# A change to a kernel

A Trainium2 kernel in Tile. Each change is traced through the code before it is run; then its result is given, and at the end why.

## The inputs

From the reference program:

~~~python
kernel_name = 'mk_xattn_ffn_d2_seqx_r4_23f0f0'
~~~

The reference program's inputs, by name, type and shape:

~~~text
x: float32 [2, 1024, 256]
ctx_1024: float32 [2, 64, 256]
L0_xattn_Wq: float32 [256, 512]
L0_xattn_Wk: float32 [256, 512]
L0_xattn_Wv: float32 [256, 512]
L0_xattn_Wo: float32 [512, 256]
L0_xattn_bo: float32 [256]
L0_ffn_W1: float32 [8, 1024, 256]
L0_ffn_b1: float32 [8, 1024]
L0_ffn_W2: float32 [8, 256, 1024]
L0_ffn_b2: float32 [8, 256]
L1_xattn_Wq: float32 [256, 256]
L1_xattn_Wk: float32 [256, 256]
L1_xattn_Wv: float32 [256, 256]
L1_xattn_Wo: float32 [256, 256]
L1_ffn_gamma_x: float32 [256]
L1_ffn_gamma_slot: float32 [256]
L1_ffn_slot_embeds: float32 [8, 128, 256]
L1_ffn_w1: float32 [256, 1024]
L1_ffn_w2: float32 [1024, 256]
~~~

## The kernel

This version passes the check below. Parts that the changes do not touch are left out, as marked.

~~~python
from contextlib import ExitStack
import concourse.bass as bass
import concourse.tile as tile
from concourse import mybir
from concourse.bass import ds, ts
from concourse.masks import make_identity
from concourse._compat import with_exitstack
FP = mybir.dt.float32
AF = mybir.ActivationFunctionType
ALU = mybir.AluOpType
AX = mybir.AxisListType
PSUM = bass.MemoryType.PSUM
P = 128
B = 2
S = 1024
D = 256
DC = D // P
NK = 64
QT = 4
QN = QT * P
NQ = B * S // QN
LN_EPS = 1e-5
RMS_EPS = 1e-12
BIG = 3.4028234e38
H0, DH0, WIN, KJ = 8, 64, 4, 16
C0 = H0 * DH0 // P
NBW = B * WIN
NG, FF = 8, 1024
OC = FF // P
GN = B * S // NG
H1, DH1 = 16, 16
C1 = H1 * DH1 // P
NPR = 4
NSLOT = 1024
EC = NSLOT // P
ST = S // P
XW = D + 2
SQ = 32
R4 = P // SQ
@with_exitstack
def tile_kernel(
# ... lines 42 to 55 left out
    w1_in: bass.AP,
    slots_in: bass.AP,
    m12_in: bass.AP,
    out: bass.AP,
):
    nc = tc.nc
    const = ctx.enter_context(tc.tile_pool(name="const", bufs=1))
    stat = ctx.enter_context(tc.tile_pool(name="stat", bufs=4))
    ps = [
        ctx.enter_context(tc.tile_pool(name=f"ps_{i}", bufs=4, space=PSUM)) for i in range(2)
    ]
    def bank(name, side=0):
        return ps[side].tile([P, 512], FP, tag="bank", name=name)
    ident = const.tile([P, P], FP, name="ident")
    make_identity(nc, ident)
    ones = const.tile([P, P], FP, name="ones")
    nc.gpsimd.memset(ones, 1.0)
    zero = const.tile([P, 1], FP, name="zero")
    nc.gpsimd.memset(zero, 0.0)
    p_half = const.tile([P, QT], FP, name="p_half")
    nc.gpsimd.memset(p_half, 0.5)
    m_half = const.tile([P, QT], FP, name="m_half")
    nc.gpsimd.memset(m_half, -0.5)
    xq = [const.tile([P, QT, D], FP, name=f"x{q}") for q in range(NQ)]
    gx = const.tile([P, DC], FP, name="gx")
    parity = const.tile([P, 2], FP, name="parity")
    nc.vector.tensor_reduce(
        parity,
        ident.rearrange("p (hp e d) -> p e hp d", e=2, d=DH1),
        AX.XY,
        ALU.add,
    )
    seT = const.tile([P, 2, DC, 512], FP, tag="seT", name="seT")
    def moments(xt, name):
        st = stat.tile([P, QT, 6], FP, tag="bn" + name[0], name=f"bn_{name}")
        mv = stat.tile([P, QT, 2], FP, tag="mv" + name[0], name=f"mv_{name}")
        for t in range(QT):
            nc.vector.bn_stats(st[:, t, :], xt[:, t, :])
            nc.vector.bn_aggr(mv[:, t, :], st[:, t, :])
        rstd = stat.tile([P, QT], FP, tag="rstd" + name[0], name=f"rstd_{name}")
        nc.gpsimd.tensor_scalar(rstd, mv[:, :, 1], LN_EPS, None, ALU.add)
        nc.gpsimd.tensor_tensor(rstd, rstd, m_half, ALU.pow)
        return mv, rstd
    def transposed(src, dst, name, side=0):
        for c in range(DC):
            pt = bank(f"pt_{name}_{c}", side)
            for t in range(QT):
                nc.tensor.transpose(pt[:, ts(t, P)], src[:, t, ts(c, P)], ident)
            nc.any.tensor_copy(dst[:, c, :], pt)
    def turned(src, dst, tr, late=False):
        for t in range(QT):
            turn = nc.vector.transpose(
                tr[:, :, :, t, :].rearrange("p r c n -> p c r n"),
                src[:, t, 0:D].rearrange("p (c r n) -> p c r n", c=DC, r=R4),
            )
            if late:
                tc.keep_in_program_order(turn)
        to = dst.rearrange("p c (t i n) -> p (c t) i n", t=QT, i=R4)
        for i in range(R4):
            for r in range(R4):
                nc.sync.dma_start(
                    out=to[ts(r, SQ), :, i, :],
                    in_=tr[ts(i, SQ), r].rearrange("p c t n -> p (c t) n"),
                )
    outr = out.rearrange("(q t p) d -> q p t d", t=QT, p=P)
    QB = NQ // B
    keep, pools = {}, {}
    def open_pool(name, **kw):
        pools[name] = ctx.enter_context(
            tc.tile_pool(name=name, bufs=1, reuse_waits="tile", **kw)
        )
        return pools[name]
    def open_keep(b):
        keep[b] = open_pool(f"keep_{b}", side=("left", "right")[b])
    xhs, xhTs = {}, {}
    lgs = [[None] * ST for _ in range(B)]
    ecs = {}
    rmaxs, zcs, mTs, mbs = {}, {}, {}, {}
    def copy(engine, dst, src):
        if engine == 0:
            nc.scalar.copy(dst, src)
        else:
            nc.vector.tensor_copy(dst, src)
    stats = {}
    def token_stats(q):
        mv, rstd = moments(xq[q], f"m_{q}")
        f = stat.tile([P, QT], FP, tag="f", name=f"f_{q}")
        nc.gpsimd.tensor_tensor(f, mv[:, :, 1], p_half, ALU.pow)
        stats[q] = mv, rstd, f
    def norm_tokens(q):
        if q not in stats:
            token_stats(q)
        mv, rstd, f = stats[q]
        tc.keep_in_program_order(
            nc.vector.tensor_scalar(f, f, float(D) ** 0.5, None, ALU.mult)
        )
        nc.vector.tensor_tensor(f, f, rstd, ALU.mult)
        nc.vector.tensor_scalar(f, f, RMS_EPS, None, ALU.max)
        nc.vector.reciprocal(f, f)
        nc.vector.tensor_tensor(f, f, rstd, ALU.mult)
        nc.vector.tensor_scalar(f, f, float(D) ** 0.5, None, ALU.mult)
        xh = keep[q // QB].tile([P, QT, XW], FP, tag=f"xh_{q % QB}", name=f"xh_{q}")
        nc.gpsimd.memset(xh[:, :, D:XW], 1.0)
        for t in range(QT):
            nc.vector.tensor_scalar(
                xh[:, t, 0:D], xq[q][:, t, :], mv[:, t, 0:1], f[:, t : t + 1],
                ALU.subtract, ALU.mult,
            )
        xhs[q] = xh
    def turn_tokens(q):
        xhT = pools["mw"].tile([P, DC, QN], FP, tag="xhT", name=f"xhT_{q}", bufs=3)
        tr = pools["mw"].tile([P, R4, DC, QT, SQ], FP, tag="tr", name=f"tr_m_{q}", bufs=2)
        turned(xhs[q], xhT, tr)
        xhTs[q] = xhT
    def logits(b, s):
        q, t = b * QB + s // QT, s % QT
        if s == 0:
            zcs[b] = stat.tile([P, ST], FP, tag="zc", name=f"zc_{b}")
            rmaxs[b] = pools["md"].tile([P, NSLOT], FP, tag="rmax", name=f"rmax_{b}")
        lg = keep[b].tile([P, NSLOT], FP, tag=f"lg_{s}", name=f"lg_{b}_{s}")
        lgs[b][s] = lg
        nm = stat.tile([P, 2], FP, tag="nm", name=f"nm_{b}_{s}")
        for n in range(NSLOT // 512):
            pl = bank(f"pl_{b}_{s}_{n}", 0)
            for dc in range(DC):
                nc.tensor.matmul(
                    pl,
                    lhsT=xhTs[q][:, dc, ts(t, P)],
                    rhs=seT[:, n, dc, :],
                    start=(dc == 0),
                    stop=(dc == DC - 1),
                )
            nc.vector.tensor_tensor_reduce(
                lg[:, ts(n, 512)], pl, zero.to_broadcast([P, 512]), -1.0,
                BIG if n == 0 else nm[:, 0:1], ALU.add, ALU.min, nm[:, n : n + 1],
            )
            rm = rmaxs[b][:, ts(n, 512)]
            if s == 1:
                nc.vector.scalar_tensor_tensor(
                    rm, lgs[b][0][:, ts(n, 512)], -1.0, pl, ALU.mult, ALU.max
                )
            elif s > 1:
                nc.vector.tensor_tensor(rm, rm, pl, ALU.max)
        if t == 0:
            ecs[q] = keep[b].tile([P, 2, QT, 512], FP, tag=f"ec_{q % QB}", name=f"ec_{q}")
        nc.scalar.activation(
            ecs[q][:, :, t, :],
            lg.rearrange("p (h n) -> p h n", h=2),
            AF.Exp,
            bias=nm[:, 1:2],
            scale=-1.0,
            accum_out=zcs[b][:, s : s + 1],
        )
    trs = {}
    def turn(q, h, late=False):
        if q < QB:
            tr = pools["m12"].tile(
                [P, R4, EC // 2, QT, SQ], FP, tag="tr", name=f"tr_{q}_{h}", bufs=2
            )
        else:
            if h == 0:
                trs[q] = keep[0].tile(
                    [P, 2, R4, EC // 2, QT, SQ], FP, tag=f"ec_{q % QB}", name=f"tr_{q}"
                )
            tr = trs[q][:, h]
        half = ecs[q][:, h]
        for t in range(QT):
            ins = nc.vector.transpose(
                tr[:, :, :, t, :].rearrange("p r c n -> p c r n"),
                half[:, t, :].rearrange("p (c r n) -> p c r n", c=EC // 2, r=R4),
            )
            if late:
                tc.keep_in_program_order(ins)
        to = half.rearrange("p a b -> p (a b)").rearrange("p (k i n) -> p k i n", i=R4, n=SQ)
        for i in range(R4):
            for r in range(R4):
                nc.sync.dma_start(
                    out=to[ts(r, SQ), :, i, :],
                    in_=tr[ts(i, SQ), r].rearrange("p c t n -> p (c t) n"),
                )
    def largest(b):
        mT = stat.tile([P, EC], FP, tag="mT", name=f"mT_{b}")
        for h in range(EC // 4):
            pm = bank(f"pm_{b}_{h}", 1)
            for c in range(4):
                nc.tensor.transpose(pm[:, ts(c, P)], rmaxs[b][:, ts(4 * h + c, P)], ident)
            nc.vector.tensor_reduce(
                mT[:, ts(h, 4)], pm.rearrange("p (c n) -> p c n", c=4), AX.X, ALU.max
            )
        dg = pools["mw"].tile([P, EC, P], FP, tag="dg", name=f"dg_{b}")
        nc.vector.tensor_tensor(
            dg,
            ident.unsqueeze(1).to_broadcast([P, EC, P]),
            mT.unsqueeze(2).to_broadcast([P, EC, P]),
            ALU.mult,
        )
        mTs[b] = dg
    def spread(b):
        dgf = mTs[b].rearrange("p c n -> p (c n)")
        mb = pools["md"].tile([P, NSLOT], FP, tag="mb", name=f"mb_{b}")
        for n in range(NSLOT // 512):
            pb = bank(f"pb_{b}_{n}", 1)
            nc.tensor.matmul(pb, lhsT=ones, rhs=dgf[:, ts(n, 512)], start=True, stop=True)
            copy(n, mb[:, ts(n, 512)], pb)
        mbs[b] = mb
    def less(b, s):
        nc.gpsimd.tensor_tensor(lgs[b][s], lgs[b][s], mbs[b], ALU.add)
    def dispatch(b, s):
        nc.scalar.activation(lgs[b][s], lgs[b][s], AF.Exp, scale=-1.0)
    slTs, prs, pts, sls, hss, m12s = {}, {}, {}, {}, {}, []
    def gather(b, c):
        pz = bank(f"psl_{b}_{c}", 0)
        for s in range(ST):
            nc.tensor.matmul(
                pz[:, 0:XW],
                lhsT=lgs[b][s][:, ts(c, P)],
                rhs=xhs[b * QB + s // QT][:, s % QT, :],
                start=(s == 0),
                stop=(s == ST - 1),
            )
        rz = stat.tile([P, 1], FP, tag="rz", name=f"rz_{b}_{c}")
        nc.vector.reciprocal(rz, pz[:, D : D + 1])
        sl = pools["m12"].tile([P, D], FP, tag="sl", name=f"sl_{b}_{c}", bufs=2)
        nc.vector.tensor_scalar(sl, pz[:, 0:D], rz, None, ALU.mult)
        sls[c] = sl
    def turn_slots(b, c):
        if c % 2 == 0:
            pts[c // 2] = bank(f"pst_{b}_{c // 2}", 1)
        pt = pts[c // 2]
        for dc in range(DC):
            nc.tensor.transpose(
                pt[:, ds(dc * 2 * P + (c % 2) * P, P)], sls[c][:, ts(dc, P)], ident
            )
        if c % 2 and c < EC - 1:
            for dc in range(DC):
                slots_out(b, c // 2, dc)
    def slots_out(b, c2, dc):
        nc.vector.tensor_scalar(
            slTs[b][:, dc, ts(c2, 2 * P)], pts[c2][:, ts(dc, 2 * P)], gx[:, dc : dc + 1],
            None, ALU.mult,
        )
    lefts, rights = [], {}
    def sum_weights():
        m1s = m12s[0]
        a11, a12 = m1s[:, 0, 0:512], m1s[:, 1, 0:512]
        a21, a22 = m1s[:, 0, 512:], m1s[:, 1, 512:]
        st = const.tile([P, DC, NSLOT], FP, tag="seT", name="m1_sums")
        s1, s2, s4 = st[:, 0, 0:512], st[:, 0, 512:], st[:, 1, 0:512]
        nc.gpsimd.tensor_tensor(s1, a21, a22, ALU.add)
        nc.gpsimd.tensor_tensor(a21, a11, a21, ALU.subtract)
        nc.gpsimd.tensor_tensor(s2, s1, a11, ALU.subtract)
        nc.gpsimd.tensor_tensor(s4, a12, s2, ALU.subtract)
        lefts.extend([a11, a12, s4, a22, s1, s2, a21])
    def sum_slots(b):
        x = slTs[b]
        b11, b12, b21, b22 = x[:, 0, 0:512], x[:, 0, 512:], x[:, 1, 0:512], x[:, 1, 512:]
        t0, t1_ = (
            keep[b].tile([P, QT, XW], FP, tag=f"xh_{i}", name=f"sl_sums_{b}_{i}").rearrange(
# ... lines 314 to 317 left out
        t1, t2, t4 = t0[:, 0:512], t0[:, 512:1024], t1_[:, 0:512]
        slots_out(b, EC // 2 - 1, 0)
        nc.vector.tensor_tensor(t1, b12, b11, ALU.subtract)
        slots_out(b, EC // 2 - 1, 1)
        nc.vector.tensor_tensor(t2, b22, t1, ALU.subtract)
        nc.vector.tensor_tensor(b12, b22, b12, ALU.subtract)
        nc.vector.tensor_tensor(t4, b21, t2, ALU.subtract)
        rights[b] = [b11, b21, b22, t4, t1, t2, b12]
    def hidden(b):
        def alone(i, j):
            to = bank(f"pmh_{b}_{j}_{i}", nb[0] % 2)
            nb[0] += 1
            nc.tensor.matmul(
                to,
                lhsT=lefts[i][:, ts(j, P)],
                rhs=slTs[b][:, i, 0:512] if i < 2 else rights[b][i],
                start=True,
                stop=True,
            )
            return to
        def gelu(h):
            nc.scalar.activation(h, h, AF.Gelu)
        NU = OC // 2
        p1s = [alone(0, 0)]
        turn_slots(b, EC - 1)
        p1s.append(alone(0, 1))
        p2 = alone(1, 0)
        sum_slots(b)
        hs = {}
        def begin(j):
            for g in range(2):
                for u in range(2):
                    fc = j + u * NU
                    if fc % 2 == 0:
                        hss[b, g, fc // 2] = keep[b].tile(
                            [P, 2, 512], FP, tag=f"lg_{4 * g + fc // 2}", name=f"mh_{b}_{g}_{fc}"
                        )
            hs[j] = [
                hss[b, g, (j + u * NU) // 2][:, j % 2, :] for g in range(2) for u in range(2)
            ]
            nc.scalar.copy(hs[j][0], p1s[j])
# ... lines 359 to 384 left out
    def next_bank(name):
        nb[0] += 1
        return bank(name, nb[0] % 2)
    def rows(to, left, right, m, steps=range(QT)):
        for k in steps:
            nc.tensor.matmul(
                to,
                lhsT=left(k, m),
                rhs=right[:, k, :],
                start=(k == 0),
                stop=(k == QT - 1),
            )
    ADD, SUB = ALU.add, ALU.subtract
    def tt(dst, x, y, op):
        nc.vector.tensor_tensor(dst, x, y, op)
    def sums(dst, x, y, op):
        for i in range(2):
            tt(dst[i], x[i], y[i], op)
    def by_tile(t):
        return t.rearrange("p (k d) -> p k d", k=QT)
    def sum_rights(m, t1, t2, t4, late=False):
        (b11, b12), (b21, b22) = m
        first = nc.vector.tensor_tensor(t1, b12, b11, SUB)
        if late:
            tc.keep_in_program_order(first)
        tt(t2, b22, t1, SUB)
        tt(t4, b21, t2, SUB)
        tt(b12, b22, b12, SUB)
    m2t = []
    def processed(b):
        m2s = m12s[1]
        right = [[m2s[:, ts(u, QT), ts(d, P)] for d in range(2)] for u in range(2)]
        if b == 0:
            t0, t1_ = (
                keep[0].tile([P, QT, XW], FP, tag=f"xh_{i}", name=f"m2_sums_{i}").rearrange(
# ... lines 420 to 426 left out
        for g in range(2):
            prs[b, g] = pools["md"].tile(
                [P, EC // 2, D], FP, tag=("rmax", "mb")[g], name=f"pr_{b}_{g}"
            )
            pr.append([prs[b, g][:, :, ts(d, P)] for d in range(2)])
# ... lines 432 to 434 left out
        def of(a):
            return lambda k, m: a[k // 2][:, k % 2, ts(m, P)]
        def prod(i, a, w):
            to = next_bank(f"pp_{b}_{i}")
            for m in range(QT):
                rows(to[:, ts(m, P)], of(a), w, m)
            return to
        p2, p1 = next_bank(f"pp_{b}_2"), next_bank(f"pp_{b}_1")
        w2, w1 = right[1][0], right[0][0]
# ... lines 444 to 451 left out
        if b == 0:
            sum_rights(right, t1, t2, t4, True)
            turn(1, 1)
        else:
# ... lines 456 to 475 left out
    def pieces(b):
        def halved(q, h):
            e = ecs[q][:, h].rearrange("p t n -> p (t n)")
            return e[:, 0:NSLOT], e[:, NSLOT:]
        def spare(i, name):
            return [
                keep[0].tile([P, NSLOT], FP, tag=f"lg_{i + j}", name=f"{name}_{j}")
                for j in range(2)
            ]
# ... lines 485 to 491 left out
    def first_sums(b):
        a11, _, a21, a22, s3 = lefts_c[b][:5]
        sums(s3, a11, a21, SUB)
        sums(a21, a21, a22, ADD)
    def combined(b):
        def kept(i, name):
            return keep[b].tile([P, 2, 512], FP, tag=f"lg_{i}", name=f"{name}_{b}")
# ... lines 499 to 505 left out
        def of(a):
            v = [i.rearrange("p (c t n) -> p c t n", c=2, t=QT) for i in a]
            return lambda k, m: v[k // 2][:, k % 2, m, :]
        def prod(i, a, w):
            to = next_bank(f"pc_{b}_{i}")
            for m in range(QT):
                rows(to[:, ts(m, P)], of(a), w, m)
            return by_tile(to)
        def add(g, d, src):
            for t in range(QT):
                add_tile(g, d, t, src[:, t, :])
        def add_tile(g, d, t, src):
            s = g * QT + t
            xt = xq[b * QB + g][:, t, :].rearrange("p (d n) -> p d n", d=2)[:, d, :]
            nc.vector.scalar_tensor_tensor(
                xt,
                src.unsqueeze(1).to_broadcast([P, d.stop - d.start, P]),
                zcs[b][:, s : s + 1],
                xt,
                ALU.mult,
                ALU.add,
            )
        def store(g, t):
            nc.sync.dma_start(
                out=outr[b * QB + g][:, t, :], in_=xq[b * QB + g][:, t, :]
            )
        lo, hi, both = slice(0, 1), slice(1, 2), slice(0, 2)
# ... lines 533 to 546 left out
        add(1, lo, p4)
        p7 = prod(7, s3, right[0][1])
        tt(u3, u3, p7, ADD)
        if b == 0:
            sums(s4, a12, s2, SUB)
        p6 = prod(6, s2, t2)
        tt(u3, u3, p6, ADD)
        add(1, both, u3)
        add(0, hi, p6)
        p5 = prod(5, a21, t1)
        add(1, hi, p5)
        for t in range(QT):
            store(1, t)
        add(0, hi, p5)
        for t in range(QT):
            p3 = next_bank(f"pc_{b}_3_{t}")[:, 0:P]
            rows(p3, of(s4), right[1][1], t)
            add_tile(0, hi, t, p3)
            store(0, t)
    with (
        tc.tile_pool(name="w1p", bufs=1, side="right") as w1p,
        tc.tile_pool(name="ln", bufs=2, side="right") as lnp,
    ):
        w1s = w1p.tile([P, 4, DC, D], FP, name="w1s")
        wk1s, wv1s, wq1s, wo1s = (w1s[:, i] for i in range(4))
        se = w1p.tile([P, EC, D], FP, name="se")
        ggb = w1p.tile([P, 2, D], FP, name="ggb")
        NCT, NPE = DC * 2 * B * NK, DC * NK
        fr = w1p.tile([P, NCT + NPE + NG * OC], FP, name="fr")
        ctxd = fr[:, 0:NCT].rearrange("p (c b e s) -> p c b e s", c=DC, b=B, e=2)
        pes = fr[:, NCT : NCT + NPE].rearrange("p (c s) -> p c s", c=DC)
        b1s = fr[:, NCT + NPE :].rearrange("p (g c) -> p g c", g=NG)
        def layernorm(xt, name, side=0):
            mv, rstd = moments(xt, name)
            hn = lnp.tile([P, QT, D], FP, tag="hn", name=f"hn_{name}")
            for t in range(QT):
                nc.vector.tensor_scalar(
                    hn[:, t, :], xt[:, t, :], mv[:, t, 0:1], rstd[:, t : t + 1],
                    ALU.subtract, ALU.mult,
                )
            hT = lnp.tile([P, DC, QN], FP, tag="hT", name=f"hT_{name}")
            transposed(hn, hT, name, side)
            return hT
        wide = ExitStack()
        wff = wide.enter_context(tc.tile_pool(name="wff", bufs=3))
        ffc = wide.enter_context(tc.tile_pool(name="ffc", bufs=1))
        weights = {}
        def load_group(g, parts=(OC,)):
            wg = wff.tile([P, OC, 2, D], FP, tag="wg", name=f"wg_{g}")
            i = 0
            for n in parts:
                nc.sync.dma_start(out=wg[:, i : i + n], in_=wff_in[g, :, i : i + n])
                i += n
            weights[g] = wg[:, :, 0, :], wg[:, :, 1, :]
        b2z = ffc.tile([P, NG, D], FP, name="b2z")
        bo_bc = ffc.tile([P, D], FP, name="bo_bc")
        mts, bss = [], []
        def product(g):
            if g not in weights:
                load_group(g)
            w1g, w2g = weights[g]
            pm = bank(f"pmt_{g}", 1)
            for oc in range(OC):
                for hc in range(DC):
                    nc.tensor.matmul(
                        pm[:, ts(hc, D)],
                        lhsT=w1g[:, oc, ts(hc, P)],
                        rhs=w2g[:, oc, :],
                        start=(oc == 0 and hc == 0),
                        stop=(oc == OC - 1 and hc == DC - 1),
                    )
            mt = ffc.tile([P, DC, D], FP, name=f"mt_{g}")
            nc.any.tensor_copy(mt, pm.rearrange("p (c n) -> p c n", c=DC))
            mts.append(mt)
        def bias_rows(g):
            acc = b2z[:, g, :]
            if g < 2:
                pp = bank(f"pp0_{g}", 1)
                for oc in range(OC):
                    j = oc % 4
                    nc.tensor.matmul(
                        pp[ds(32 * j, 32), 0:D],
                        lhsT=b1s[:, g, oc : oc + 1].to_broadcast([P, 32]),
                        rhs=weights[g][1][:, oc, :],
                        start=(oc < 4),
                        stop=(oc >= 4),
                    )
                nc.vector.scalar_tensor_tensor(
                    acc, pp[:, 0:D], 1.0 / 32.0, acc, ALU.mult, ALU.add
                )
                return
            for oc in range(OC):
                nc.vector.scalar_tensor_tensor(
                    acc, weights[g][1][:, oc, :], b1s[:, g, oc : oc + 1], acc, ALU.mult, ALU.add
                )
        def bias(g):
            pb = bank(f"pbs_{g}", 1)
            nc.tensor.matmul(pb[:, 0:D], lhsT=ones, rhs=b2z[:, g, :], start=True, stop=True)
            bs = ffc.tile([P, D], FP, name=f"bs_{g}")
            nc.any.tensor_copy(bs, pb[:, 0:D])
            bss.append(bs)
        hTfs = {}
        def norm_ff(q, side=0):
            hTfs[q] = layernorm(xq[q], f"f0_{q}", side)
        def feed_forward(q, side=0):
            for i in range(QN // GN):
                g = q * (QN // GN) + i
                xg = xq[q][:, ts(i, 2), :]
                nc.gpsimd.tensor_tensor(
                    xg, xg, bss[g].unsqueeze(1).to_broadcast([P, 2, D]), ALU.add
                )
                po = bank(f"po_{g}", side)
                for t in range(2):
                    for dc in range(DC):
# ... lines 661 to 670 left out
        def load_layer1():
            nc.sync.dma_start(out=w1s, in_=w1_in)
            nc.sync.dma_start(out=se, in_=slots_in)
            nc.sync.dma_start(out=gx, in_=gx_in)
            nc.sync.dma_start(out=ggb, in_=gammas.partition_broadcast(P))
        with tc.tile_pool(name="p0", bufs=1) as p0, tc.tile_pool(name="a0", bufs=2) as a0:
            wk0s = p0.tile([P, DC, H0 * DH0], FP, name="wk0s")
            wv0s = p0.tile([P, DC, H0 * DH0], FP, name="wv0s")
            wq0s = p0.tile([P, C0, D], FP, name="wq0s")
            wo0s = p0.tile([P, C0, D], FP, name="wo0s")
            xTs = {}
            def load_quad(q):
                xTs[q] = p0.tile([P, DC, QN], FP, tag="xT", name=f"xT{q}", bufs=3)
                nc.sync.dma_start(out=xTs[q], in_=xT[q])
                nc.sync.dma_start(out=xq[q], in_=x[q])
            nc.gpsimd.memset(b2z, 0.0)
            load_group(0, (1, 1, 2, 2, 2))
# ... lines 688 to 690 left out
            ):
                nc.sync.dma_start(out=t_, in_=s_)
            load_quad(0)
            load_group(1, (4, 4))
# ... lines 695 to 700 left out
            hcT = p0.tile([P, DC, B, NK], FP, name="hcT")
# ... lines 702 to 707 left out
            wqm = p0.tile([P, C0], FP, name="wqm")
# ... lines 709 to 714 left out
            kT = p0.tile([P, C0, P], FP, name="kT")
            vblk = p0.tile([P, C0, NBW, 2, KJ], FP, name="vblk")
# ... lines 717 to 748 left out
            wk = p0.tile([P, DC, NBW, H0 * KJ], FP, name="wk")
            for dc in range(DC):
                pws = [bank(f"pwk_{dc}_{e}") for e in range(2)]
                for c in range(C0):
                    for e in range(2):
                        r = slice(e * DH0, (e + 1) * DH0)
                        nc.tensor.matmul(
                            pws[e][:, ts(c, P)],
                            lhsT=wq0s[r, c, ts(dc, P)],
                            rhs=kT[r, c, :],
                            start=True,
                            stop=True,
                        )
                wkv = wk[:, dc].rearrange("p w (c e j) -> p e c w j", e=2, c=C0)
# ... lines 763 to 766 left out
            vw = p0.tile([P, NBW, D], FP, name="vw")
            for g in range(NBW // 2):
                pw = bank(f"pvw_{g}")
                for i in range(2):
                    for c in range(C0):
                        nc.tensor.matmul(
                            pw[ds(32 * c, 32), ts(i, D)],
                            lhsT=vblk[:, c, 2 * g + i].rearrange("p e j -> p (e j)"),
                            rhs=wo0s[:, c, :],
                            start=True,
                            stop=True,
                        )
                nc.vector.tensor_tensor(
# ... lines 780 to 785 left out
            def weigh(q):
                _, rstd = moments(xq[q], f"a0_{q}")
                psc = bank(f"psc_{q}")
                for t in range(QT):
# ... lines 790 to 797 left out
                NGR = QT * H0
                pscv = psc.rearrange("p (g j) -> p g j", j=KJ)
                mx = stat.tile([P, NGR], FP, tag="mx", name=f"mx_{q}")
                nc.vector.tensor_reduce(mx, pscv, AX.X, ALU.max)
                e_t = a0.tile([P, NGR, KJ], FP, tag="e_t", name=f"e_{q}")
# ... lines 803 to 808 left out
                sm = stat.tile([P, NGR], FP, tag="sm", name=f"sm_{q}")
                nc.vector.tensor_reduce(sm, e_t, AX.X, ALU.add)
                nc.vector.reciprocal(sm, sm)
                at = a0.tile([P, NGR, KJ], FP, tag="at", name=f"at_{q}")
# ... lines 813 to 816 left out
            def attend(q):
# ... lines 818 to 821 left out
                atT = a0.tile([P, QN], FP, tag="atT", name=f"atT_{q}")
                nc.scalar.copy(atT, pat)
                for i in range(2):
                    po = bank(f"po0_{q}_{i}")
                    for k in range(2):
                        t = 2 * i + k
                        nc.tensor.matmul(
                            po[:, ts(k, D)],
                            lhsT=atT[:, ts(t, P)],
                            rhs=vw[:, (q * QT + t) // 2, :],
                            start=True,
                            stop=True,
                        )
                    xi = xq[q][:, ts(i, 2), :]
                    nc.vector.tensor_tensor(
                        xi, xi, po.rearrange("p (t d) -> p t d", t=2), ALU.add
# ... lines 838 to 868 left out
        norm_ff(2)
        bias(5)
        bias_rows(6)
        feed_forward(2)
        bias(6)
        with (
            tc.tile_pool(name="a1c", bufs=1, side="right") as a1c,
            tc.tile_pool(name="a1", bufs=2, side="right") as a1,
        ):
            sn = a1c.tile([P, EC], FP, name="sn")
            gg = ggb[:, 0, :]
            def slot_norms():
                sq = a1c.tile([P, D], FP, name="sq")
                p_half8 = a1c.tile([P, EC], FP, name="p_half8")
                nc.gpsimd.memset(p_half8, 0.5)
                for c in range(EC):
                    nc.scalar.activation(
                        sq, se[:, c, :], AF.Square, accum_out=sn[:, c : c + 1]
                    )
                nc.gpsimd.tensor_tensor(sn, sn, p_half8, ALU.pow)
                nc.vector.tensor_scalar(sn, sn, RMS_EPS, None, ALU.max)
                nc.vector.reciprocal(sn, sn)
                nc.vector.tensor_scalar(sn, sn, float(D) ** 0.5, None, ALU.mult)
                nc.vector.tensor_tensor(gg, gg, ggb[:, 1, :], ALU.mult)
            def turn_slot_rows(h):
                for c in range(h * QT, (h + 1) * QT):
                    tc.keep_in_program_order(
                        nc.vector.scalar_tensor_tensor(
                            se[:, c, :], se[:, c, :], sn[:, c : c + 1], gg, ALU.mult, ALU.mult
                        )
                    )
                tr = lnp.tile([P, R4, DC, QT, SQ], FP, tag="tr", name=f"tr_se_{h}")
                turned(se[:, ts(h, QT), :], seT[:, h], tr, late=True)
            kblk = a1c.tile([P, C1, B, 2, NK], FP, name="kblk")
            pk = bank("pk1", 1)
            for c in range(C1):
                for dc in range(DC):
                    nc.tensor.matmul(
                        pk[:, ts(c, P)],
                        lhsT=wk1s[:, dc, ts(c, P)],
                        rhs=ctxd[:, dc, :, 0, :],
                        start=(dc == 0),
                        stop=(dc == DC - 1),
                    )
            for c in range(C1):
                for e in range(2):
                    nc.scalar.activation(
                        kblk[:, c, :, e, :],
                        pk[:, ts(c, P)].rearrange("p (b s) -> p b s", b=B),
                        AF.Copy,
                        scale=parity[:, e : e + 1],
                    )
            vblk1 = a1c.tile([P, B, H1 // 2, 2, DH1], FP, name="vblk1")
            nc.gpsimd.memset(vblk1, 0.0)
            pv = bank("pv1", 1)
            for b in range(B):
                for dc in range(DC):
                    nc.tensor.matmul(
                        pv[:, ts(b, D)],
                        lhsT=ctxd[:, dc, b].rearrange("p e s -> p (e s)"),
                        rhs=wv1s[:, dc, :],
                        start=(dc == 0),
                        stop=(dc == DC - 1),
                    )
            pvv = pv.rearrange("p (b r e d) -> p b r e d", b=B, e=2, d=DH1)
            for e in range(2):
                r = slice(e * NK, (e + 1) * NK)
                nc.scalar.copy(vblk1[r, :, :, e, :], pvv[r, :, :, e, :])
            hTs, qTs, oTs = {}, {}, {}
            def queries(q):
                qTs[q] = a1.tile([P, C1, QN], FP, tag="qT", name=f"qT_{q}")
                for c in range(C1):
                    pq = bank(f"pq_{q}_{c}", 1)
                    for dc in range(DC):
                        nc.tensor.matmul(
                            pq,
                            lhsT=wq1s[:, dc, ts(c, P)],
                            rhs=hTs[q][:, dc, :],
                            start=(dc == 0),
                            stop=(dc == DC - 1),
                        )
                    nc.any.tensor_copy(qTs[q][:, c, :], pq)
            def output(q, halves=(0, 1)):
                for i in halves:
                    pf = bank(f"pf_{q}_{i}", 1)
                    for k in range(2):
                        for c in range(C1):
                            nc.tensor.matmul(
                                pf[:, ts(k, D)],
                                lhsT=oTs[q][:, c, ts(2 * i + k, P)],
                                rhs=wo1s[:, c, :],
                                start=(c == 0),
                                stop=(c == C1 - 1),
                            )
                    xi = xq[q][:, ts(i, 2), :]
                    nc.vector.tensor_tensor(
                        xi, xi, pf.rearrange("p (t d) -> p t d", t=2), ALU.add
                    )
            slot_norms()
            hTs[0] = layernorm(xq[0], "a1_0", 1)
            product(7)
            norm_ff(NQ - 1)
            turn_slot_rows(0)
            bias_rows(7)
            vsum = a1c.tile([P, C1, B], FP, name="vsum")
            pvs = bank("pvs", 1)
            for c in range(C1):
                for b in range(B):
                    nc.tensor.matmul(
                        pvs[:, 2 * (c * B + b) : 2 * (c * B + b) + 2],
                        lhsT=vblk1[:, b, ts(c, NPR)].rearrange("p r e d -> p (r e d)"),
                        rhs=ones[:, 0:2],
                        start=True,
                        stop=True,
                    )
            nc.vector.tensor_scalar(
                vsum,
                pvs[:, 0 : 2 * C1 * B].rearrange("p (c b k) -> p c b k", c=C1, k=2)[:, :, :, 0],
                0.5,
                None,
                ALU.mult,
            )
            queries(0)
            bias(7)
            work = ExitStack()
            for q in range(NQ):
                b = q * QN // S
                oTs[q] = a1.tile([P, C1, QN], FP, tag="oT", name=f"oT_{q}")
                for c in range(C1):
                    if c == 1 and q == 0:
                        turn_slot_rows(1)
                    if c == 0 and q > 1:
                        norm_tokens(q - 2)
                        turn_tokens(q - 2)
                    psgs = [bank(f"psg_{q}_{c}_{j}") for j in range(NPR)]
                    for j in range(NPR):
                        r = ds(32 * j, 32)
                        nc.tensor.matmul(
                            psgs[j],
                            lhsT=kblk[r, c, b].rearrange("p e s -> p (e s)"),
                            rhs=qTs[q][r, c, :],
                            start=True,
                            stop=True,
                        )
                    sg = a1.tile([P, NPR, QN], FP, tag="sg", name=f"sg_{q}_{c}")
                    for j in range(NPR):
                        nc.scalar.activation(
                            sg[:, j, :], psgs[j], AF.Tanh, scale=0.5 * DH1**-0.5
                        )
                    if c == 0:
                        if q == 0:
                            feed_forward(NQ - 1, 1)
                            wide.close()
                            open_keep(0)
                            open_pool("md")
                            pools["mw"] = work.enter_context(
                                tc.tile_pool(name="mw", bufs=1, reuse_waits="tile")
                            )
                        if q + 1 < NQ:
                            hTs[q + 1] = layernorm(xq[q + 1], f"a1_{q + 1}", 1)
                        if q > 0:
                            output(q - 1, (0, 1) if q + 1 < NQ else (0,))
                        if 0 < q < 3:
                            token_stats(q - 1)
                    elif q + 1 < NQ:
                        queries(q + 1)
                    else:
                        output(q - 1, (1,))
                        logits(0, 0)
                    po = bank(f"poT_{q}_{c}", 1)
                    for j in range(NPR):
                        nc.tensor.matmul(
                            po[ds(32 * j, 32), :],
                            lhsT=vblk1[:, b, NPR * c + j].rearrange("p e d -> p (e d)"),
                            rhs=sg[:, j, :],
                            start=True,
                            stop=True,
                        )
                    nc.vector.tensor_scalar(
                        oTs[q][:, c, :], po, 0.5, vsum[:, c, b : b + 1], ALU.mult, ALU.add
                    )
            output(NQ - 1)
    ctx.enter_context(tc.manual_schedule(engines={mybir.EngineType.Activation}))
    open_keep(1)
    open_pool("slp", side="right")
    for u in range(1, B * ST + 2):
        b, s = divmod(u, ST)
        if b < B:
            if u in (1, 3):
                norm_tokens(QB + u // 2)
                turn_tokens(QB + u // 2)
            logits(b, s)
        v = u - ST
        if v == 1:
            nc.vector.reciprocal(zcs[0], zcs[0])
            largest(0)
        if v == 2:
            spread(0)
        if 2 <= v < 2 + ST:
            less(0, v - 2)
        if 3 <= v < 3 + ST:
            dispatch(0, v - 3)
    dispatch(0, ST - 1)
    nc.vector.reciprocal(zcs[1], zcs[1])
    largest(1)
    spread(1)
    work.close()
    m12 = open_pool("m12")
    ms = m12.tile([P, DC * FF + OC * D], FP, name="ms")
    m12s += [
        ms[:, 0 : DC * FF].rearrange("p (c n) -> p c n", c=DC),
        ms[:, DC * FF :].rearrange("p (c n) -> p c n", c=OC),
    ]
    nc.sync.dma_start(out=ms, in_=m12_in)
    for b in range(B):
        slTs[b] = pools["slp"].tile([P, DC, NSLOT], FP, tag="slT", name=f"slT_{b}")
        for c in range(EC):
            gather(b, c)
            if c > 0:
                turn_slots(b, c - 1)
            if b == 0 and c in (1, 3, 5):
                turn(c // 4, c // 2 % 2, c == 5)
            if b == 1 and c % 2 == 0:
                turn(QB + c // 4, c // 2 % 2, True)
            if b == 0:
                less(1, c)
                if c > 0:
                    dispatch(1, c - 1)
        if b == 0:
            dispatch(1, ST - 1)
            sum_weights()
        hidden(b)
        with tc.manual_schedule(engines={mybir.EngineType.DVE, mybir.EngineType.PE}):
            processed(b)
            combined(b)
def kernel(**inputs):
    import numpy as _np
    import concourse.bacc as _bacc
    from concourse.bass_utils import run_bass_kernel_spmd as _run
    a = {k: _np.asarray(v) for k, v in inputs.items()}
    pos = _np.arange(NK, dtype=_np.float32)[:, None]
    denom = _np.power(
        _np.float32(10000.0), 2.0 * _np.arange(D // 2, dtype=_np.float32) / _np.float32(D)
    ).astype(_np.float32)
    ang = (pos / denom).astype(_np.float32)
    pe = _np.zeros((NK, D), dtype=_np.float32)
    pe[:, 0::2] = _np.sin(ang)
    pe[:, 1::2] = _np.cos(ang)
    def by_row(t):
        return t.reshape(-1, P, t.shape[-1]).transpose(1, 0, 2)
    def flat(*ts):
        return _np.concatenate([t.reshape(P, -1) for t in ts], axis=1)
    ctx2 = _np.repeat(a["ctx_1024"][:, None], 2, axis=1).reshape(2 * B * NK, D).T
    b1 = a["L0_ffn_b1"].reshape(NG, P, OC).transpose(1, 0, 2)
    gammas = _np.stack([a["L1_ffn_gamma_x"], a["L1_ffn_gamma_slot"]])
    laid = [
        ("x", a["x"].reshape(NQ, QT, P, D).transpose(0, 2, 1, 3)),
        ("xT", a["x"].reshape(NQ, QN, DC, P).transpose(0, 3, 2, 1)),
        ("front", flat(by_row(ctx2), by_row(pe.T), b1)),
        ("wq0", by_row(a["L0_xattn_Wq"].T)),
# ... lines 1129 to 1147 left out
    ]
    nc = _bacc.Bacc("TRN2", target_bir_lowering=False, num_devices=1, dynamic_dma_scratch_size=1024)
    arrays, args = {}, []
    for name, v in laid:
        v = _np.ascontiguousarray(v)
        arrays[f"in_{name}_dram"] = v
        args.append(
            nc.dram_tensor(
# ... lines 1156 to 1158 left out
    args.append(nc.dram_tensor("out_0_dram", (B * S, D), FP, kind="ExternalOutput").ap())
    with tile.TileContext(nc) as tc:
        tile_kernel(tc, *args)
    r = _run(nc, [arrays], core_ids=[0])
    return r.results[0]["out_0_dram"].reshape(B, S, D)
~~~

## The check

Each version is built for the chip and then run in the instruction-level simulator with its race detector on. The run must end, and the outputs must be finite and agree with the reference within bounds. A version can fail by a data race, a semaphore race, a deadlock, NaN or inf, wrong values, a read of memory that it has not written, or a refusal by the build. The simulator fills memory that was never written with NaN and refuses most reads of bytes that still belong to an earlier tile. Tile gives a tile its slot at its first write; tiles of one tag take their slots in the order in which the code first writes them, while other ready work may be reordered; a deadlock over slots is found when the kernel is built.

## Change 1, to the kernel above

~~~diff
--- before.py
+++ after.py
@@ -85,7 +85,7 @@
         AX.XY,
         ALU.add,
     )
-    seT = const.tile([P, 2, DC, 512], FP, tag="seT", name="seT")
+    seT = const.tile([P, 2, R4, DC, QT, SQ], FP, tag="seT", name="seT")
     def moments(xt, name):
         st = stat.tile([P, QT, 6], FP, tag="bn" + name[0], name=f"bn_{name}")
         mv = stat.tile([P, QT, 2], FP, tag="mv" + name[0], name=f"mv_{name}")
@@ -102,7 +102,7 @@
             for t in range(QT):
                 nc.tensor.transpose(pt[:, ts(t, P)], src[:, t, ts(c, P)], ident)
             nc.any.tensor_copy(dst[:, c, :], pt)
-    def turned(src, dst, tr, late=False):
+    def squares(src, tr, late=False):
         for t in range(QT):
             turn = nc.vector.transpose(
                 tr[:, :, :, t, :].rearrange("p r c n -> p c r n"),
@@ -110,6 +110,8 @@
             )
             if late:
                 tc.keep_in_program_order(turn)
+    def turned(src, dst, tr):
+        squares(src, tr)
         to = dst.rearrange("p c (t i n) -> p (c t) i n", t=QT, i=R4)
         for i in range(R4):
             for r in range(R4):
@@ -117,6 +119,16 @@
                     out=to[ts(r, SQ), :, i, :],
                     in_=tr[ts(i, SQ), r].rearrange("p c t n -> p (c t) n"),
                 )
+    def turned_by_square(src, dst, tr, late=False):
+        squares(src, tr, late)
+        for i in range(R4):
+            for r in range(R4):
+                nc.sync.dma_start(
+                    out=dst[ts(r, SQ), i].rearrange("p c t n -> p (c t n)"),
+                    in_=tr[ts(i, SQ), r].rearrange("p c t n -> p (c t n)"),
+                )
+    def in_order(x, dc):
+        return x[:, :, dc].rearrange("p i t n -> p t i n")
     outr = out.rearrange("(q t p) d -> q p t d", t=QT, p=P)
     QB = NQ // B
     keep, pools = {}, {}
@@ -181,7 +193,7 @@
                 nc.tensor.matmul(
                     pl,
                     lhsT=xhTs[q][:, dc, ts(t, P)],
-                    rhs=seT[:, n, dc, :],
+                    rhs=in_order(seT[:, n], dc),
                     start=(dc == 0),
                     stop=(dc == DC - 1),
                 )
@@ -242,7 +254,7 @@
             nc.vector.tensor_reduce(
                 mT[:, ts(h, 4)], pm.rearrange("p (c n) -> p c n", c=4), AX.X, ALU.max
             )
-        dg = pools["mw"].tile([P, EC, P], FP, tag="dg", name=f"dg_{b}")
+        dg = pools["md"].tile([P, EC, P], FP, tag="rmax", name=f"dg_{b}")
         nc.vector.tensor_tensor(
             dg,
             ident.unsqueeze(1).to_broadcast([P, EC, P]),
@@ -576,7 +588,7 @@
         ctxd = fr[:, 0:NCT].rearrange("p (c b e s) -> p c b e s", c=DC, b=B, e=2)
         pes = fr[:, NCT : NCT + NPE].rearrange("p (c s) -> p c s", c=DC)
         b1s = fr[:, NCT + NPE :].rearrange("p (g c) -> p g c", g=NG)
-        def layernorm(xt, name, side=0):
+        def normed(xt, name):
             mv, rstd = moments(xt, name)
             hn = lnp.tile([P, QT, D], FP, tag="hn", name=f"hn_{name}")
             for t in range(QT):
@@ -584,6 +596,9 @@
                     hn[:, t, :], xt[:, t, :], mv[:, t, 0:1], rstd[:, t : t + 1],
                     ALU.subtract, ALU.mult,
                 )
+            return hn
+        def layernorm(xt, name, side=0):
+            hn = normed(xt, name)
             hT = lnp.tile([P, DC, QN], FP, tag="hT", name=f"hT_{name}")
             transposed(hn, hT, name, side)
             return hT
@@ -898,7 +913,7 @@
                         )
                     )
                 tr = lnp.tile([P, R4, DC, QT, SQ], FP, tag="tr", name=f"tr_se_{h}")
-                turned(se[:, ts(h, QT), :], seT[:, h], tr, late=True)
+                turned_by_square(se[:, ts(h, QT), :], seT[:, h], tr, late=True)
             kblk = a1c.tile([P, C1, B, 2, NK], FP, name="kblk")
             pk = bank("pk1", 1)
             for c in range(C1):
@@ -935,6 +950,11 @@
                 r = slice(e * NK, (e + 1) * NK)
                 nc.scalar.copy(vblk1[r, :, :, e, :], pvv[r, :, :, e, :])
             hTs, qTs, oTs = {}, {}, {}
+            def norm_queries(q, late=False):
+                hn = normed(xq[q], f"a1_{q}")
+                hTs[q] = a1.tile([P, R4, DC, QT, SQ], FP, tag="hTa", name=f"hTa_{q}", bufs=3)
+                tr = lnp.tile([P, R4, DC, QT, SQ], FP, tag="tr", name=f"tr_a_{q}")
+                turned_by_square(hn, hTs[q], tr, late)
             def queries(q):
                 qTs[q] = a1.tile([P, C1, QN], FP, tag="qT", name=f"qT_{q}")
                 for c in range(C1):
@@ -943,7 +963,7 @@
                         nc.tensor.matmul(
                             pq,
                             lhsT=wq1s[:, dc, ts(c, P)],
-                            rhs=hTs[q][:, dc, :],
+                            rhs=in_order(hTs[q], dc),
                             start=(dc == 0),
                             stop=(dc == DC - 1),
                         )
@@ -965,10 +985,12 @@
                         xi, xi, pf.rearrange("p (t d) -> p t d", t=2), ALU.add
                     )
             slot_norms()
-            hTs[0] = layernorm(xq[0], "a1_0", 1)
+            norm_queries(0)
             product(7)
             norm_ff(NQ - 1)
             turn_slot_rows(0)
+            norm_queries(1)
+            norm_queries(2)
             bias_rows(7)
             vsum = a1c.tile([P, C1, B], FP, name="vsum")
             pvs = bank("pvs", 1)
@@ -996,6 +1018,8 @@
                 oTs[q] = a1.tile([P, C1, QN], FP, tag="oT", name=f"oT_{q}")
                 for c in range(C1):
                     if c == 1 and q == 0:
+                        norm_queries(3, True)
+                    if c == 1 and q == 1:
                         turn_slot_rows(1)
                     if c == 0 and q > 1:
                         norm_tokens(q - 2)
@@ -1024,8 +1048,6 @@
                             pools["mw"] = work.enter_context(
                                 tc.tile_pool(name="mw", bufs=1, reuse_waits="tile")
                             )
-                        if q + 1 < NQ:
-                            hTs[q + 1] = layernorm(xq[q + 1], f"a1_{q + 1}", 1)
                         if q > 0:
                             output(q - 1, (0, 1) if q + 1 < NQ else (0,))
                         if 0 < q < 3:
@@ -1071,7 +1093,6 @@
     dispatch(0, ST - 1)
     nc.vector.reciprocal(zcs[1], zcs[1])
     largest(1)
-    spread(1)
     work.close()
     m12 = open_pool("m12")
     ms = m12.tile([P, DC * FF + OC * D], FP, name="ms")
@@ -1086,6 +1107,8 @@
             gather(b, c)
             if c > 0:
                 turn_slots(b, c - 1)
+            elif b == 0:
+                spread(1)
             if b == 0 and c in (1, 3, 5):
                 turn(c // 4, c // 2 % 2, c == 5)
             if b == 1 and c % 2 == 0:
~~~

### Trace

1. The diff in order:
   - `seT` becomes `[P, 2, R4, DC, QT, SQ]`, same tag in `const`.
   - `turned` is split. `squares` does the DVE 32x32 transposes and `turned` keeps the old DMAs. `turned_by_square` writes a block-major destination.
   - `in_order(x, dc)` is a new view, used as `rhs` in `logits`.
   - `dg` moves from pool `mw`, tag `dg`, to pool `md`, tag `rmax`.
   - `layernorm` is split into `normed` and `layernorm`.
   - `turn_slot_rows` uses `turned_by_square`.
   - `norm_queries` is new: tiles `hTa` (a1, bufs=3) and `tr_a_q` (lnp, tag `tr`). `queries` reads `in_order(hTs[q], dc)`.
   - Queries for 0, 1, 2 are normed ahead and 3 at q=0, c=1. `turn_slot_rows(1)` moves to q=1, c=1. The per-q `layernorm` goes.
   - `spread(1)` moves from before `work.close()` to just after `gather(0, 0)`.

2. Size of `seT`: 2·4·2·4·32 = 2048 floats, against 2·2·512 = 2048 before. `m1_sums` under the same tag is `[P, 2, 1024]`, also 2048. The slot is unchanged.

3. Does the new layout hold the same numbers? The old destination was `(t, i, n)` of feature row `32r+p`, taken from `tr[ts(i, SQ), r]`. The new one is `dst[ts(r, SQ), i]`, a contiguous run `(c, t, n)` of 2·4·32 = 256, from an equal run of 256. `in_order` takes `x[:, :, dc]`, which is (i, t, n), and views it as (t, i, n). Column t·128 + i·32 + n then reads offset i·256 + dc·128 + t·32 + n. For t=0, i=0, n=0 that is dc·128. For t=3, i=3, n=31 it is 768 + dc·128 + 127, the last element for dc=1 being 1023. Every token lands at its old column.

4. Is the operand legal? The moving operand has the partition dim plus steps 32, 256, 1 with counts 4, 4, 32: four dims and 512 columns into one bank. Partitions come from dim 0 alone, as the Trainium skill's SBUF page requires. The 16 DMAs per tile fill all four partition groups times four i, so every byte is written before the matmuls read.

5. `hTa` with bufs=3: tiles 0, 1, 2 are written, then 3 needs 0's slot. `queries(0)` comes before the loop, and `norm_queries(3, True)` stands in q=0, c=1, after it. Tile 0's readers do not need tile 3, so that slot frees. `xq[3]` is finished by `feed_forward(NQ - 1, 1)` at q=0, c=0, ahead of `norm_queries(3, True)`.

6. `turn_slot_rows(1)` at q=1, c=1 still precedes `logits(0, 0)` at q=3, c=1, so both halves of `seT` have writers first. `hn` and `tr` in `lnp` rotate over two slots, and each tile's readers come right behind its writers. Three `hTa` slots of 4 KiB are added, but the total for that phase is not added up here.

7. Now `dg` under tag `rmax`. `md` has bufs=1 and no `bufs=` is given, so one slot serves `rmax_0`, `rmax_1`, `dg_0`, `dg_1`. In which order are they first written? The loop has `u` from 1, `b, s = divmod(u, 8)` and `v = u - 8`. `rmax_0` is first written at b=0, s=1 (u=1). At u=9 the pass is b=1, s=1, v=1: `logits(b, s)` comes first, and with `s == 1` its `scalar_tensor_tensor(rm, ...)` makes the first write of `rmax_1`. Only then does `if v == 1:` call `largest(0)`, which writes `dg_0`. The order is `rmax_0`, `rmax_1`, `dg_0`, `dg_1`.

8. Can `rmax_1` get the slot? It needs `rmax_0`'s readers, the transposes into `pm_0_0` and `pm_0_1`. These stand later in the code but need only `rmax_0`, complete at u=7, and PSUM side 1 banks. PE is not under manual schedule here (only Activation is), so they can go ahead. `rmax_1` obtains the slot.

9. Can `dg_0` get it? It must follow `rmax_1`'s release. `rmax_1` is updated at s=1..7 (u=9..15) and read last by `largest(1)`, after the loop: `nc.tensor.transpose(pm[:, ts(c, P)], rmaxs[b][...], ident)` into `pm_1_0` and `pm_1_1`. So `dg_0` waits for those transposes.

10. Do those transposes wait on `dg_0`? Their banks are `bank(f"pm_{b}_{h}", 1)`, one tag "bank" in `ps[1]`, four slots. The same tag holds `pb_0_0` and `pb_0_1`, from `spread(0)` at u=10, in code order before `pm_1_0`. Tiles of a tag are first written in code order, so the matmul into `pb_0_0` must precede the first transpose into `pm_1_0`. That matmul is `rhs=dgf[:, ts(n, 512)]`, which reads `dg_0`. The circle: `dg_0` → release of `rmax_1` → transposes into `pm_1_0` → first write of `pb_0_0` → `dg_0`.

11. Does anything open that circle? Four banks do not help, since the order of first writes, not the count, binds. Before the change `dg_0` had its own slot in `mw`, needing only `mT_0`, so `pb_0_0` was writable at u=10. Reordering DVE or PE work cannot move `dg_0` ahead of `rmax_1` within a tag.

12. Activation shows a second pull the same way. Its order is fixed by `manual_schedule`, and `copy(0, ...)` of `spread(0)` is a `nc.scalar.copy` at u=10. Blocked there, Exp of s=3 and later cannot run. Tag `nm` (bufs=4) then holds s=3..6, and `nm_1_7` waits for Exp of s=3. The `rm` update of s=7 reads only `pl`, so this alone might be stepped around; step 10's circle does not depend on it.

13. `spread(1)` after `gather(0, 0)`: `mTs[1]` is set by `largest(1)`, and `less(1, 0)` follows in the same pass, so names and reads line up. Now that `dg` is in `md`, `work.close()` takes nothing it needs. `dg_1` would follow `dg_0` normally, were `dg_0` ever written.

14. Weighing: the layout change and the earlier query norms hold up. The single `rmax` slot takes `rmax_1` before `dg_0`, while `rmax_1` is freed only behind `pb_0_0`, which reads `dg_0`. This rests on printed lines and holds on every schedule that keeps tag order. A space refusal is the lesser possibility. The forecast is a slot deadlock found at the build.

Verdict before the run: it deadlocks (chance of passing: 10 in 100).

### Result

The version deadlocked.

~~~text
DeadlockException: Deadlock detected!
Tile dg_0_1766 (needed by I-1767, InstTensorTensor from kernel.py::258) is waiting for a slot of tag 'rmax' of pool 'md' (bufs=1); all of that tag's slots are held by rmax_1_1726.
Tile nm_1_7_1851 (needed by I-1855, InstCustomDveAnt from kernel.py::200) is waiting for a slot of tag 'nm' of pool 'stat' (bufs=4); all of that tag's slots are held by nm_1_3_1790, nm_1_4_1805, nm_1_5_1821, nm_1_6_1836.
If the tiles on a line above must be live at the same time, raise bufs= for their tag or give some of them another tag.
  line 1183, in kernel: with tile.TileContext(nc) as tc:
~~~

## Trying a fix

Steps 9 and 10 found it: dg_0_1766 waits for the one slot of 'rmax', held by rmax_1_1726; nm_1_7_1851 is the backlog. dg needs a slot whose holder never waits for it. Tag 'mb' offers one: dg_0, mb_0, dg_1, mb_1, without adding bytes.

~~~diff
--- before.py
+++ after.py
@@ -255,5 +255,5 @@
                 mT[:, ts(h, 4)], pm.rearrange("p (c n) -> p c n", c=4), AX.X, ALU.max
             )
-        dg = pools["md"].tile([P, EC, P], FP, tag="rmax", name=f"dg_{b}")
+        dg = pools["md"].tile([P, EC, P], FP, tag="mb", name=f"dg_{b}")
         nc.vector.tensor_tensor(
             dg,
~~~

mb_0 needs only both pb_0 matmuls to have read dg_0, and two banks hold their results. dg_1 then needs mb_0 released by less(0, 7), which precedes largest(1), and mb_1 needs only the pb_1 matmuls. All these tiles have 1024 floats, so no space is added. The remaining risk is a fault later in the schedule or in the new layout that the deadlock hid; it weighs less than the closed circle. Chance of passing: 86 in 100.

The patched version passed the check.

The run confirms that `dg` under tag `mb` builds and passes, and that the new layout passes with it; the patched version was not run on a chip. The patch cures the fault for the check. It gives up some overlap: `mb_0` waits for both `pb_0` matmuls, and `dg_1` waits for `less(0, 7)`.

## Why change 1 failed

The check's stated terms give the rule: tiles of one tag take their slots in the order of first writes. With one slot, a tile must not wait behind a longer-lived one whose last readers need it. Before the change `dg` had its own tag in `mw`, so no `rmax` tile could stand in front of it.

On a chip. The build stops while the instructions are being ordered, so no program exists and nothing reaches a chip.

The trace in hindsight. The cause was reached: steps 7, 9 and 10 decided it, and the message confirms step 9's wait of `dg_0` for `rmax_1`.

Step 12 is false in "reads only `pl`": the line is `nc.vector.tensor_tensor(rm, rm, pl, ALU.max)`, which reads `rm` too. Its count of `nm` slots, s=3..6, matches the message exactly. Step 7's list of the tiles in the `rmax` slot is incomplete: `processed` later puts `pr_0_0` and `pr_1_0` under that tag, and the fix's list for `mb` likewise leaves out `pr_0_1` and `pr_1_1`. All four are first written after `dg_1`, so they do not touch the circle.

Step 10's bank circle follows from the stated tag order, but the message lists no bank tile, so whether it stopped the build by itself is not shown. Step 6's space doubt is settled by the patched version: it keeps the same `hTa` tiles, and `dg` has the size of the `mb` and `rmax` tiles, 1024 floats per partition. The layout of steps 3 and 4 was not run in the failing version, but the patched version keeps it unchanged and passed.

To carry over. When a tile moves to a one-slot tag, list that tag's first writes in loop order; if a longer-lived tile comes first, check whether its last readers depend on the moved tile, including through a manually ordered engine.
